# A change to a kernel

A Trainium2 kernel in raw Bass. Each change is traced through the code before it is run; then its result is given, and at the end why.

## The inputs

The reference program's inputs, by name, type and shape:

~~~text
x: float32 [3125, 64]
src: int32 [100000]
dst: int32 [100000]
edge_attr_128: float32 [100000, 128]
edge_attr_64: float32 [100000, 64]
edge_type_32: int32 [100000]
L0_gnn_relation_weight: float32 [32, 64, 64]
L0_gnn_res_w1: float32 [64, 64]
L0_gnn_res_w2: float32 [64, 64]
L2_gnn_W_f: float32 [256, 64]
L2_gnn_b_f: float32 [64]
L2_gnn_W_s: float32 [256, 64]
L2_gnn_b_s: float32 [64]
L3_gnn_W1l: float32 [64, 320]
L3_gnn_b1l: float32 [320]
L3_gnn_W1r: float32 [64, 320]
L3_gnn_b1r: float32 [320]
L3_gnn_att1: float32 [5, 64]
L3_gnn_bias1: float32 [64]
L3_gnn_W2l: float32 [64, 320]
L3_gnn_b2l: float32 [320]
L3_gnn_W2r: float32 [64, 320]
L3_gnn_b2r: float32 [320]
L3_gnn_att2: float32 [5, 64]
L3_gnn_bias2: float32 [64]
L3_gnn_Wfc: float32 [64, 64]
L3_gnn_bfc: float32 [64]
~~~

## The kernel

This version passes the check below. Parts that the changes do not touch are left out, as marked.

~~~python
from contextlib import ExitStack, contextmanager
import concourse.bass as bass
from concourse import mybir
P = 128
N, D = 3125, 64
E = 100000
R = 32
H = 5
HD = H * D
DE = 128
NB = N // 125
NR = P * NB
# ... lines 13 to 21 left out
CH = EP // CS
WD = 5
# ... lines 24 to 31 left out
EG = 4
CW = P * EG
NC = EP // CW
WN = NB
NWIN = N // WN
WC = WN * H
LP, LQ = 108, 3
LS = LP * LQ
U = 6
# ... lines 41 to 46 left out
KC = 12
# ... lines 48 to 50 left out
JX = J + XC
NK = JX // KC
# ... lines 53 to 66 left out
        self.eng, self.sem, self.n, self.turn = eng, sem, 0, None
# ... lines 68 to 73 left out
    def wait(self, at=None):
# ... lines 75 to 79 left out
        self.before, self.each, self.turn = self.n, each, i * each
# ... lines 81 to 83 left out
        self.turn = None
class Space:
    used = {}
# ... lines 87 to 98 left out
    def own(self, name):
        used = Space.used
        used[name] = used.get(name, 0) + 1
# ... lines 102 to 135 left out
        made = s.sem("made")
# ... lines 137 to 209 left out
def first_tables(nc, g, a):
# ... lines 211 to 215 left out
    with phase(nc) as t:
# ... lines 217 to 237 left out
        first_i, first = t.sb("first_i", [CH // 7, 7], i32), t.sb("first", [CH // 7, 7])
# ... lines 239 to 244 left out
        before = t.sb("before", [P, max(SQ, PT) + 1, J], bf16)
# ... lines 246 to 250 left out
        loaded, made, dve, cols, wide, spread, cols_turned, taken, rows_in, grouped, group_out = (
            t.sem(n) for n in ("loaded", "made", "dve", "cols", "wide", "spread", "cols_turned", "taken", "rows_in",
                               "grouped", "group_out"))
# ... lines 254 to 469 left out
class Tiles:
    GS = 4
    NG = (TS + GS - 1) // GS
    RING = 3
    FIRST = 3
# ... lines 475 to 481 left out
        self.numbers, self.unit = s.sb("lane_numbers", [P, 2, P], bf16), s.sb("unit", [P, P], bf16)
# ... lines 483 to 487 left out
        self.stored = [s.sem(f"tile_stored{k}") for k in range(tiles)]
# ... lines 489 to 497 left out
    def dve_begin(self, c, v, lane):
# ... lines 499 to 504 left out
        v.tensor_copy(self.unit[:, :], self.g.ident[:, :]).then_inc(self.rows_made, 1)
        c.link(v.memset(self.cols[:, :, :, :, :], -1.0))
        v.wait_ge(self.spread, 2)
    def pe_begin(self, pe):
        pe.wait_ge(self.rows_made, 3)
        for e in range(2):
            pe.transpose(self.iota[:, e * (P // 2):(e + 1) * (P // 2), :].rearrange("p w e -> p (w e)"), self.numbers[:, e, :],
                         self.unit[:, :]).then_inc(self.spread, 1)
        pe.sem_inc(self.counted, self.NG)
    def products(self, pe, i, r, n):
        NG, GS, k, tile = self.NG, self.GS, int(n >= self.FIRST), i * self.tiles + r
# ... lines 516 to 526 left out
    def act_begin(self, act):
        act.sem_inc(self.moved, self.RING)
        for k in range(self.tiles):
            act.sem_inc(self.stored[k], 16)
    def move(self, act, i, r, n):
        tile, m = i * self.tiles + r, min(self.GS, TS - n * self.GS)
        if n == 0:
            act.wait_ge(self.stored[r], i * 16 + 16)
# ... lines 535 to 537 left out
    def store(self, sp, i, r):
# ... lines 539 to 541 left out
        sp.dma_start(self.g.adj[at, :], self.tile[:, r].rearrange("p a c -> p (a c)")).then_inc(self.stored[r], 16)
    def sp_end(self, sp, turns):
        for r in range(self.tiles):
            sp.wait_ge(self.stored[r], (turns + 1) * 16)
def relation_rows(nc, g, a):
# ... lines 547 to 549 left out
    TB = 3
# ... lines 551 to 554 left out
    with phase(nc) as s:
# ... lines 556 to 562 left out
        got = [[s.pool_sem(g, 2 * k + e) for e in range(2)] for k in range(2)]
# ... lines 564 to 571 left out
        with nc.Block() as block:
# ... lines 573 to 582 left out
                def turn(i, first, last):
                    for k in range(2):
                        x = i * 2 + k
                        base = nc.values_load_multi_w_load_instructions(
                            g.pair_base[0:1, bass.ds(x * M, M)], engines=[mybir.EngineType.SP], min_val=0, max_val=NR // PN - BP,
                            skip_runtime_bounds_check_because="bounded where the table is made")[1]
                        for m in range(M):
                            n = k * M + m
                            sp.wait_ge(paired, batch(i, n) + 1)
                            sp.dma_start(window[:, n % 2], blocks[:, bass.ds(base[m], BP), 0:D]).then_inc(window_in[n % 2], 16)
                            if m == 2:
                                if not (last and k == 1):
                                    sp.wait_ge(hot_ready, x * M + 1)
                                    load_locs(x + 1, 1 - k)
                            if n == 2 and not first:
                                tiles.store(sp, i - 1, 2)
                            if n == 7:
                                tiles.store(sp, i, 0)
                            if n == 12:
                                tiles.store(sp, i, 1)
                            if m == 4 and not (first and k == 0):
                                store_runs(x - 1, 1 - k)
# ... lines 605 to 615 left out
            def _(pool):
                pool.iota(lane_i[:, :], pattern=[[1, 1]], base=-1, channel_multiplier=-1).then_inc(numbered, 1)
                for x in range(NCH):
# ... lines 619 to 621 left out
                    for j in range(K):
                        if j % (K // M) == 0:
                            pool.wait_ge(paired, x * M + j // (K // M) + 1)
                        pool.indirect_dma_start(rows[:, k, j, :], None, g.hpx,
                                                bass.IndirectOffsetOnAxis(g.hpST[:, x * K + j:x * K + j + 1], 0)).then_inc(got[k][j // KH], 16)
# ... lines 627 to 648 left out
            def _(act):
# ... lines 650 to 662 left out
                def store_rows(i, k, m):
                    e, part = divmod(m, 2)
                    at, here = bass.ds((i * 2 + k) * K + e * KH, KH), rows[:, k, e * KH:(e + 1) * KH, part * D:(part + 1) * D]
                    if part == 0:
                        act.wait_ge(got[k][e], i * (16 * KH) + 16 * KH)
# ... lines 668 to 670 left out
                def turn(i, first, last):
                    for n in range(2 * M):
                        k, m = divmod(n, M)
                        if n + 1 < 2 * M:
                            pair_hots(i, n + 1)
                        elif not last:
                            pair_hots(i + 1, 0)
                        for r, part in parts_at[n]:
                            tiles.move(act, i, r, part)
                        if m < 4 and k == 0 and not first:
                            store_rows(i - 1, 1, m)
                        if m < 4 and k == 1:
                            store_rows(i, 0, m)
# ... lines 684 to 716 left out
                def turn(i, last):
                    for n in range(2 * M):
                        runs(i, n)
                        if n in UNIT_AT and not (last and UNIT_AT[n][0] == TB):
                            r, half = UNIT_AT[n]
                            tiles.one_hots(c, v, i * TB + r, half)
# ... lines 723 to 731 left out
def relation_scores(nc, g):
    B, HK = 4, K // 2
    TURNS = NCH // B
    with phase(nc) as s:
# ... lines 736 to 746 left out
        made, dve, degrees, total, before, sq, sqd = (
            s.sem(n) for n in ("made", "dve", "degrees", "total", "before", "sq", "sqd"))
        each = lambda name: [s.sem(f"{name}{k}") for k in range(B)]
        z_in, ef_in, t_in = (each(n) for n in ("z_in", "ef_in", "t_in"))
        summed, tanh, scaled, reduced, scored, turned, moved, stored, back = (
            s.sem(n) for n in ("summed", "tanh", "scaled", "reduced", "scored", "turned", "moved", "stored", "back"))
# ... lines 753 to 759 left out
        with nc.Block() as block:
            @block.sync
            def _(sp):
# ... lines 763 to 771 left out
                sp.dma_start(g.score_rows[0].rearrange("(q r e) -> r q e", q=CQ, e=CE), rows[:, :, :]).then_inc(stored, 16)
                sp.wait_ge(stored, 16)
                sp.dma_start(g.score[:, 0, :], g.score_rows[0].rearrange("(p j) -> p j", p=P)).then_inc(back, 16)
                sp.wait_ge(back, 16)
# ... lines 776 to 789 left out
                def turn(i, last):
                    for k in range(B):
                        x = i * B + k
                        act.wait_ge(summed, x + (B + 1))
                        act.activation(ef[:, k], ef[:, k], ACT.Tanh).then_inc(tanh, 1)
                        if not last:
                            load_dst(act, mybir.EngineType.Activation, x + B, k, HK)
# ... lines 797 to 835 left out
                def turn(i, last):
                    for k in range(B):
                        if k + 1 < B:
                            add(i, k + 1)
                        elif not last:
                            add(i + 1, 0)
                        if not last:
                            count(i + 1, k)
                        reduce(i, k)
# ... lines 845 to 920 left out
def carry_over(nc, g, s, heads, first, last, out, combine):
# ... lines 922 to 928 left out
    ready, turned, scanned, back, chain = (s.sem(f"carry_{n}") for n in ("ready", "turned", "scanned", "back", "chain"))
    with nc.Block() as block:
        @block.vector
        def _(v):
# ... lines 933 to 945 left out
            v.wait_ge(back, 1)
            c.link(v.tensor_copy(out, pt[:, :, 0:heads]))
        @block.tensor
        def _(pe):
            pe.transpose(ps[0:heads, 0, :], last, g.ident[:, :])
            pe.transpose(ps[0:heads, 1, :], first, g.ident[:, :]).then_inc(turned, 1)
            pe.wait_ge(scanned, 1)
            pe.transpose(pt[:, 0, 0:heads], left[0:heads, 0:P], g.ident[0:heads, 0:heads])
            pe.transpose(pt[:, 1, 0:heads], right[0:heads, 1:P + 1], g.ident[0:heads, 0:heads]).then_inc(back, 1)
# ... lines 955 to 1018 left out
class Sums:
    def __init__(self, g, s, queue_sems):
# ... lines 1021 to 1025 left out
        self.free, self.stored = [s.sem(f"free{k}") for k in range(2)], queue_sems
# ... lines 1027 to 1047 left out
    def turn(self, act, i, k):
        act.wait_ge(self.scanned, i * 2 + k + 3)
        act.wait_ge(self.free[k], i + 1)
        act.activation(self.run[:, k], self.sums[:, k].rearrange("p c j -> p j c"), ACT.Copy).then_inc(self.ready, 1)
    def store(self, eng, i, k):
        eng.wait_ge(self.ready, i * 2 + k + 3)
        eng.dma_start(self.g.scanned[0:EP, :].rearrange("(p j) c -> p (j c)", p=P)[:, bass.ds((i * 2 + k) * (K * D), K * D)],
                      self.run[:, k].rearrange("p j c -> p (j c)")).then_inc(self.stored[k], 16)
    def store_all(self, eng):
        for k in range(2):
            eng.sem_inc(self.free[k], 1)
        with eng.Fori(0, NCH // 2) as i:
            for k in range(2):
                self.store(eng, i, k)
                eng.wait_ge(self.stored[k], i * 16 + 16)
                eng.sem_inc(self.free[k], 1)
def weighted_sums(nc, g):
    with phase(nc) as s:
# ... lines 1066 to 1068 left out
        got = [s.sem(f"got{k}") for k in range(2)]
        dve_c, weighted, relaid, firsts = s.sem("dve_c"), s.sem("weighted"), s.sem("relaid"), s.sem("firsts")
        with nc.Block() as block:
            @block.sync
            def _(sp):
                with sp.Fori(0, NCH // 2) as i:
                    for k in range(2):
                        sp.wait_ge(relaid, i * 2 + k + 1)
                        sp.dma_start(rows[:, k].rearrange("p j c -> p (j c)"),
                                     g.x_src[0:EP, :].rearrange("(p j) c -> p (j c)", p=P)[:, bass.ds((i * 2 + k) * (K * D), K * D)]
                                     ).then_inc(got[k], 16)
            @block.vector
            def _(v):
                c = Chain(v, dve_c)
                sums.dve_begin(c, v)
                def weigh(i, k):
                    c.link(v.tensor_copy(ws[:, k, :], g.score[:, 0, bass.ds((i * 2 + k) * K, K)]))
                    v.wait_ge(got[k], i * 16 + 16)
# ... lines 1087 to 1102 left out
                def turn(i, last):
                    weigh(i, 1)
                    scan(i, 0)
                    if not last:
                        weigh(i + 1, 0)
                    scan(i, 1)
# ... lines 1109 to 1130 left out
                def turn(i, last):
                    relay(i, 1)
                    sums.turn(act, i, 0)
                    if not last:
                        relay(i + 1, 0)
                    sums.turn(act, i, 1)
# ... lines 1137 to 1143 left out
class StartRows:
    PARTS, FIRST = 16, 5
# ... lines 1146 to 1159 left out
class NodeSums:
# ... lines 1161 to 1163 left out
        self.part, self.carried = s.sb("part", [P, NB, D]), s.sb("carried", [P, 2, D])
# ... lines 1165 to 1185 left out
    def add(self, v):
        v.wait_ge(self.got_e, 16 * NB)
        v.wait_ge(self.kept, len(self.groups))
        v.tensor_tensor(self.out[:, :, :], self.out[:, :, :], self.part[:, :, :], ALU.add).then_inc(self.chain, 1)
# ... lines 1190 to 1289 left out
        turned, ready, made, evac = (s.sem(n) for n in ("turned", "ready", "made", "evac"))
# ... lines 1291 to 1293 left out
                def turn(b):
                    if b >= 2:
                        pe.wait_ge(ready, b - 1)
                    for n in range(S):
                        last = pe.transpose(psT[:, b % 2, n * P:(n + 1) * P], srcs[n][:, b, :], g.ident[:, :])
                    last.then_inc(turned, 1)
# ... lines 1300 to 1397 left out
        self.loaded, self.made, self.dve = t.sem("groups_in"), t.sem("joins_made"), t.sem("joins_dve")
# ... lines 1399 to 1431 left out
def propagate(nc, g, y, joins, dinv2, steps):
    B, T = 3, 6
# ... lines 1434 to 1436 left out
    with phase(nc) as s:
# ... lines 1438 to 1442 left out
        tile_in, product, stored = several("tile_in", T), several("product", T), several("stored", B)
        summed, join_in, joined, kept, scaled, high, trimmed, low, split, done = (
            s.sem(n) for n in ("summed", "join_in", "joined", "kept", "scaled", "high", "trimmed", "low", "split", "y_done"))
        got = [s.pool_sem(g, q) for q in range(WD)]
        chunk = lambda q: slice(q * CB, (q + 1) * CB)
        at = lambda step, i, k: (step * TURNS + i) * T + k
        with nc.Block() as block:
# ... lines 1450 to 1494 left out
            def _(v):
                v.sem_inc(summed, B)
                for step in range(steps):
# ... lines 1498 to 1504 left out
                    for q in range(WD):
                        if step:
                            v.wait_ge(got[q], step * 16)
# ... lines 1508 to 1522 left out
                for q in range(WD):
                    v.wait_ge(got[q], steps * 16)
# ... lines 1525 to 1527 left out
            def _(act):
                for k in range(B):
                    act.sem_inc(stored[k], 16)
                for step in range(steps):
# ... lines 1532 to 1538 left out
                    with act.Fori(0, TURNS) as i:
                        for k in range(T):
# ... lines 1541 to 1543 left out
                            act.wait_ge(stored[k % B], (i * (T // B) + (step * TURNS * (T // B) + k // B)) * 16 + 16)
                            act.activation(run[:, k % B, :], psR[0:TC, k % B, 0:D], ACT.Copy).then_inc(kept, 1)
                            act.wait_ge(kept, at(step, i, k) + 1)
                            act.dma_start(g.step_rows[bass.ds((i * T + k) * TC, TC), :], run[:, k % B, :]).then_inc(stored[k % B], 16)
            @block.gpsimd
            def _(pool):
                for step in range(steps):
                    for k in range(B):
                        pool.wait_ge(stored[k], ((step + 1) * (NT // B) + 1) * 16)
                    for q in range(WD):
                        pool.indirect_dma_start(y[0:NW // WD, q * WD:(q + 1) * WD, :].rearrange("p b c -> p (b c)"), None,
                                                g.step_rows.rearrange("(s d) c -> s (d c)", d=WD),
                                                bass.IndirectOffsetOnAxis(g.last_step[:, q:q + 1], 0)).then_inc(got[q], 16)
                for q in range(WD):
                    pool.wait_ge(got[q], steps * 16)
def add_norm(nc, g, terms, first=None):
# ... lines 1560 to 1574 left out
def put_nodes(nc, g, h, a, w1, w2, b3, ones3):
    G = b3.shape[1] // (2 * D)
    with phase(nc) as s:
        row, low = s.sb("bias_row", [1, G * 2 * D]), s.sb("low", [1, 3, G * 2 * D], bf16)
        put, sent, got = s.sem("put"), s.pool_sem(g, 0), s.pool_sem(g, 1)
        w_in, b_in, moved, chain, split = (s.sem(n) for n in ("w_in", "b_in", "b_moved", "b_chain", "b_split"))
        with nc.Block() as block:
# ... lines 1582 to 1598 left out
            def _(pool):
# ... lines 1600 to 1603 left out
                pool.indirect_dma_start(g.row_start[:, :], None, g.table,
                                        bass.IndirectOffsetOnAxis(g.row0[:, 0:1], 0)).then_inc(got, 16)
                pool.wait_ge(got, 16)
                pool.wait_ge(sent, 16 * NB)
            @block.vector
            def _(v):
# ... lines 1610 to 1612 left out
                v.wait_ge(b_in, G * 32)
# ... lines 1614 to 1618 left out
def gated_convolution(nc, g, a):
    G = 4
    NG = K // G
    SPR = 4
    with phase(nc) as s:
# ... lines 1624 to 1632 left out
        sums = Sums(g, s, [s.sem(f"stored{k}") for k in range(2)])
# ... lines 1634 to 1637 left out
        LEAD = 4
        got = [s.pool_sem(g, e) for e in range(LEAD)]
        dve_c = s.sem("dve_c")
        turned, both_out, made, logs, low, sig, chained, multiplied = (
            s.sem(n) for n in ("turned", "both_out", "made", "logs", "low", "sig", "chained", "multiplied"))
        grp = lambda i, k, n: i * (2 * NG) + (k * NG + n + 1)
        ahead = 2 * NG
        with nc.Block() as block:
            @block.sync
            def _(sp):
# ... lines 1648 to 1658 left out
                def turn(i, last):
                    load_edges(i, 0)
                    load_starts(i, 1)
                    load_edges(i, 1)
                    if not last:
                        load_starts(i + 1, 0)
                    sums.store(sp, i, 0)
                    sp.wait_ge(sums.stored[0], i * 16 + 16)
                    sp.sem_inc(sums.free[0], 1)
# ... lines 1668 to 1672 left out
            def _(pool):
                for n in range(NCH * NG):
                    x, m = divmod(n, NG)
                    pool.wait_ge(turned, ahead + max(n - LEAD + 1, 0))
                    for j in range(m * G, (m + 1) * G):
                        pool.indirect_dma_start(both[:, x % 2, j, D:2 * D], None, g.table,
                                                bass.IndirectOffsetOnAxis(g.srcI[:, x * K + j:x * K + j + 1], 0)
                                                ).then_inc(got[n % LEAD], 16)
            @block.tensor
            def _(pe):
# ... lines 1683 to 1685 left out
                def turn(i, odd):
                    for n in range(2 * NG + 1):
                        if n < 2 * NG:
                            k, m = divmod(n, NG)
                            if m == 0:
                                pe.wait_ge(spread[k], i * 2 + (odd + 2))
                            at = odd * (2 * NG) + n
                            pe.wait_ge(got[at % LEAD], i * (4 * NG // LEAD * LANDED) + (at // LEAD + 1) * LANDED)
                            pe.wait_ge(both_out, grp(i * 2 + odd, 0, n))
                            for j in range(G):
                                last = pe.transpose(psB[:, n % 2, j, :], both[:, k, m * G + j, :], g.ident[:, :])
                            last.then_inc(turned, 1)
                        if n >= 1:
                            q = n - 1
                            k, m = divmod(q, NG)
                            if m == 0:
                                pe.wait_ge(loaded_e[k], i * 32 + (odd * 16 + 16))
                            pe.wait_ge(both_out, grp(i * 2 + odd, 0, q) + 2)
                            pe.wait_ge(logs, grp(i * 2 + odd, 0, max(q - 4, -1)) + 1)
                            pe.wait_ge(low, grp(i * 2 + odd, 0, max(q - 4, -1)) + 1)
                            pe.matmul(psZ[:, q % 4].rearrange("p j c -> p (j c)"), ones3[:, :], b3[:, :], start=True,
                                      stop=False, skip_group_check=True)
                            for j in range(G):
                                pe.matmul(psZ[:, q % 4, j, :], bothT[:, q % 2, j, :], w1[:, :], start=False, stop=False,
                                          skip_group_check=True)
                                last = pe.matmul(psZ[:, q % 4, j, :], eaT[:, k, m * G + j, :], w2[:, :], start=False, stop=True,
                                                 skip_group_check=True)
                            last.then_inc(made, 1)
# ... lines 1714 to 1717 left out
            def _(act):
# ... lines 1719 to 1722 left out
                act.sem_inc(sums.stored[1], 16)
                def turn(i, first):
                    for n in range(2 * NG + 2):
                        if n == 4 and not first:
                            sums.turn(act, i - 1, 1)
                            sums.store(act, i - 1, 1)
                        if n == NG + 5:
                            sums.turn(act, i, 0)
                            act.wait_ge(sums.stored[1], i * 16 + 16)
                            act.sem_inc(sums.free[1], 1)
                        if n < 2 * NG:
                            act.wait_ge(turned, grp(i, 0, n) + ahead)
                            act.wait_ge(made, grp(i, 0, n) + (ahead - 2))
                            act.activation(bothT[:, n % 2], psB[:, n % 2], ACT.Copy).then_inc(both_out, 1)
                        if 1 <= n <= 2 * NG:
                            q = n - 1
                            act.wait_ge(made, grp(i, 0, q) + ahead)
                            if q >= 4:
                                act.wait_ge(low, grp(i, 0, q - 4) + 1)
                            act.activation(la[:, q % 4], psZ[:, q % 4], ACT.Abs).then_inc(chained, 1)
                            act.wait_ge(chained, i * (4 * NG) + 2 * q + 1)
                            act.activation(la[:, q % 4], la[:, q % 4], ACT.Exp, scale=-1.0).then_inc(chained, 1)
                            act.wait_ge(chained, i * (4 * NG) + 2 * q + 2)
                            act.activation(la[:, q % 4], la[:, q % 4], ACT.Ln, bias=1.0).then_inc(logs, 1)
                        if n >= 2:
                            q = n - 2
                            act.wait_ge(low, grp(i, 0, q) + 1)
                            act.activation(gate[:, q % 4], gate[:, q % 4], ACT.Exp).then_inc(sig, 1)
# ... lines 1751 to 1755 left out
                act.wait_ge(sums.stored[1], (NCH // 2 + 1) * 16)
            @block.vector
            def _(v):
# ... lines 1759 to 1764 left out
                def spread_starts(i, k, part, parts):
# ... lines 1766 to 1769 left out
                    end = scan_columns(v, both[:, k], starts[:, k], both[:, 1 - k, K - 1, 0:D], cont_row,
                                       D * part // parts, D * (part + 1) // parts)
                    if part == parts - 1:
                        c.link(end)
                        v.sem_inc(spread[k], 1)
                def multiply(i, q):
# ... lines 1776 to 1780 left out
                    v.tensor_tensor(sums.msg[:, k, :, m * G:(m + 1) * G].rearrange("p c g -> p g c"), core[:, q % 2], gate[:, q % 4],
# ... lines 1782 to 1785 left out
                def turn(i, last):
                    for n in range(2 * NG + 3):
                        if 0 <= n - 1 < SPR:
                            spread_starts(i, 1, n - 1, SPR)
                        if 0 <= n - NG - 1 < SPR and not last:
                            spread_starts(i + 1, 0, n - NG - 1, SPR)
                        if n >= 3:
                            multiply(i, n - 3)
                        if 1 <= n <= 2 * NG:
                            q = n - 1
                            v.wait_ge(logs, grp(i, 0, q) + 1)
                            if q >= 2:
                                v.wait_ge(multiplied, grp(i, 0, q - 2))
                            v.scalar_tensor_tensor(gate[:, q % 4], psZ[:, q % 4, :, 0:D], 0.0, la[:, q % 4, :, 0:D],
                                                   ALU.min, ALU.subtract)
                            v.scalar_tensor_tensor(core[:, q % 2], psZ[:, q % 4, :, D:2 * D], 0.0, la[:, q % 4, :, D:2 * D],
                                                   ALU.max, ALU.add).then_inc(low, 1)
                spread_starts(0, 0, 0, 1)
                before = c.n
                with v.Fori(0, NCH // 2 - 1) as i:
# ... lines 1806 to 1853 left out
def window_steps(g, a, t, psW, psT):
    first_i, first = t.sb("wfirst_i", [NC // 2, 2], i32), t.sb("wfirst", [NC // 2, 2])
# ... lines 1856 to 1858 left out
    before = t.sb("wbefore", [LP, LQ, NC], bf16)
    step, ch, chI = t.sb("wstep", [LP, LQ]), t.sb("wch", [LP, LQ]), t.sb("wchI", [LP, 2, LQ], i32)
    raw, loc = t.sb("wraw", [LP, LQ, CW], i32), t.sb("wloc", [LP, LQ, CW])
    loaded, made, dve, spread, wide, chosen, rows_in, ready, turned, kept, back = (
        t.sem(n) for n in ("loaded", "made", "dve", "spread", "wide", "chosen", "rows_in", "ready", "turned", "kept", "back"))
    got = t.pool_sem(g, 2)
    def sync(sp):
# ... lines 1866 to 1872 left out
        sp.dma_start(g.steps[0:1, :, :].rearrange("o n s -> o (n s)"),
                     g.step_table.rearrange("(o n) s -> o (n s)", o=1)).then_inc(back, 16)
        sp.wait_ge(back, 16)
# ... lines 1876 to 1880 left out
    def gather(pool):
        pool.wait_ge(chosen, 1)
        for q in range(LQ):
            pool.indirect_dma_start(raw[:, q, :], None, a["dst"].rearrange("(c e) -> c e", e=CW),
                                    bass.IndirectOffsetOnAxis(chI[:, 0, q:q + 1], 0)).then_inc(got, 16)
        pool.wait_ge(got, LQ * 16)
# ... lines 1887 to 1898 left out
    def vector(v):
# ... lines 1900 to 1906 left out
        c.link(v.tensor_copy(first[:, :], first_i[:, :]))
        c.link(v.tensor_scalar(first[:, :], first[:, :], 1.0 / WN, -0.48, ALU.mult, ALU.add))
        c.link(v.tensor_scalar(first[:, :], first[:, :], WHOLE, -WHOLE, ALU.add, ALU.add))
        c.link(v.tensor_tensor(diag[:, :, :], first[:, :].unsqueeze(2).to_broadcast([NC // 2, 2, NC // 2]),
# ... lines 1911 to 1936 left out
def edge_tables(g, a, t, psP, psT):
# ... lines 1938 to 1946 left out
    part = t.sb("epart", [P, 1])
# ... lines 1948 to 1952 left out
    made, dve, src_in, dst_in, summed, totals = (t.sem(n) for n in ("made", "dve", "src_in", "dst_in", "summed", "totals"))
    upto_out, upto_in, parted, counted, chosen, rows_in, ready, turned, tab, back = (
        t.sem(n) for n in ("upto_out", "upto_in", "parted", "counted", "chosen", "rows_in", "ready", "turned", "tab", "back"))
    got = t.pool_sem(g, 3)
# ... lines 1957 to 1960 left out
    def sync(sp):
# ... lines 1962 to 1972 left out
        sp.dma_start(g.firsts[0:1, :], g.first_tab.rearrange("(o n) -> o n", o=1)).then_inc(back, 16)
        sp.wait_ge(back, 16)
# ... lines 1975 to 1981 left out
    def gather(pool):
        pool.wait_ge(chosen, 1)
        pool.indirect_dma_start(dstX_i[:, :], None, a["dst"].rearrange("(c e) -> c e", e=CE),
                                bass.IndirectOffsetOnAxis(cx_i[:, 0:1], 0)).then_inc(got, 16)
        pool.indirect_dma_start(srcX_i[:, :], None, a["src"].rearrange("(c e) -> c e", e=CE),
                                bass.IndirectOffsetOnAxis(cx_i[:, 0:1], 0)).then_inc(got, 16)
        pool.wait_ge(got, 32)
# ... lines 1989 to 2003 left out
    def vector(v):
# ... lines 2005 to 2007 left out
        c.link(v.tensor_copy(part[:, :], part_i[:, :]))
        c.mark(v.tensor_scalar(g.node_lane[:, :], part[:, :], 1.0, None, ALU.add))
# ... lines 2010 to 2037 left out
        c.link(v.tensor_scalar(is_le[:, :], upto[:, :], part[0:XC, 0:1], None, ALU.is_le))
# ... lines 2039 to 2042 left out
        c.link(v.tensor_tensor(nth[:, :], part[0:XC, :], ex[:, :], ALU.subtract))
# ... lines 2044 to 2061 left out
        c.link(v.tensor_copy(homeX_i[:, :], homeX[:, :]))
        v.sem_inc(ready, 1)
        v.wait_ge(turned, 3)
        c.mark(v.tensor_copy(g.srcT[:, J:JX], psT[:, 4, 0:XC]))
        c.link(v.tensor_scalar(inside[:, :], psT[:, 4, XC:2 * XC], 0.0, None, ALU.is_ge))
        c.link(v.scalar_tensor_tensor(g.mask[:, J:JX], psT[:, 4, XC:2 * XC], float(WR), inside[:, :], ALU.is_lt, ALU.mult))
    return load, sync, prepare, gather, tensor, vector
def gat_edges(nc, g, h, selfs):
    G, SLOTS, TB = 4, 3, 3
    TURN = 2 * KC
    NG = TURN // G
    KS = TURN // SLOTS
    GS = KS // G
    batches = [range(b, min(b + 4, NB)) for b in range(0, NB, 4)]
    SB = 5
    ST = NB // SB
    HALF = NG // 2
    SELF = [(0, 3), (3, SB)]
    EACH = NG + len(SELF)
    EARLY = [(0, n) for n in range(HALF)] + [(1, 0)] + [(0, n) for n in range(HALF, NG)] + [(1, 1)]
    LATE = [(0, n) for n in range(NG)]
    MORE = ST * len(SELF)
    assert NK % 4 == 0 and SB * ST == NB and KC // G == HALF and EACH % 2 == 0 and KS * SLOTS == TURN and GS * G == KS and KC % G == 0
    with phase(nc) as s:
        stage = s.sb("stage_i", [P, SLOTS, KS], i32)
        rows, near = s.sb("rows_p", [P, SLOTS, KS, TR]), s.sb("near", [WR, KC * CE], bf16)
        parts = s.sb("parts_r", [WR, NWR, ZH])
        locs, hot = s.sb("locs", [WR, 2, KC * CE], u8), s.sb("hot_t", [WR, 2, KC * CE])
        lz = s.sb("lz", [P, 2, G, ZH])
        tab, hT = s.sb("tab_rows", [P, TB, ZH]), s.sb("hT", [P, NR])
        psZ = s.ps("psZ", [P, 2, G, 512])
        slots = lambda name, n: [s.sem(f"{name}{k}") for k in range(n)]
        locs_in, tab_put = slots("locs_in", 2), slots("tab_put", TB)
        used, stored, index_in = (slots(n, SLOTS) for n in ("slot_used", "stored", "index_in"))
        got = [s.pool_sem(g, k) for k in range(SLOTS)]
        staged, put = s.sem("staged"), s.sem("x_put")
        hot_made, made, added, prod, scored, neared = (s.sem(n) for n in ("hot_made", "made", "added", "prod", "scored", "neared"))
        padded, n_turned, n_source, n_dest = (s.sem(n) for n in ("padded", "n_turned", "n_source", "n_dest"))
        hT_by, tab_by, parts_by = ([s.sem(f"{name}_{e}") for e in ("act", "dve")] for name in ("hT", "tab", "parts"))
        joined = s.sem("weights_joined")
        edge = lambda i, n: i * NG + (n + 1)
        unit = lambda i, n, early: (i * EACH if early else i * NG + MORE) + (n + 1)
        flat = lambda t: t.rearrange("k h c -> k (h c)")
        pick = lambda at: nc.values_load_multi_w_load_instructions(
            g.firsts[0:1, bass.ds(at, KC)], engines=[mybir.EngineType.PE], min_val=0, max_val=NWR - 1,
# ... lines 2107 to 2112 left out
        with nc.Block() as block:
            @block.sync
            def _(sp):
                sp.dma_start(g.node_rows.rearrange("(p b) c -> p b c", b=NB)[:, :, ZH:TR], h[:, :, :]).then_inc(put, 16)
                for k in range(SLOTS):
                    sp.dma_start(stage[:, k, :], g.srcT[:, k * KS:(k + 1) * KS]).then_inc(index_in[k], 16)
# ... lines 2119 to 2121 left out
                def load_locs(i, k):
                    sp.wait_ge(hot_made, i * 2 + k + 1)
                    sp.dma_start(locs[:, k, :], g.loc_rows[bass.ds((i * 2 + k) * KC, KC), :].rearrange("j e -> (j e)").partition_broadcast(WR)
                                 ).then_inc(locs_in[k], 16)
                def load_index(i, k):
                    at = bass.ds(i * TURN + k * KS, KS)
                    sp.dma_start(stage[:, k, :], g.srcT[:, at]).then_inc(index_in[k], 16)
                def store(i, k, last):
                    sp.wait_ge(got[k], i * (16 * KS) + 16 * KS)
                    if not last:
                        load_index(i + 1, k)
                    sp.dma_start(g.x_src.rearrange("(j p) c -> p j c", p=P)[:, bass.ds(i * TURN + k * KS, KS), :],
                                 rows[:, k, :, ZH:TR]).then_inc(stored[k], 16)
                load_locs(0, 0)
                with sp.Fori(0, NK // 2 - 1) as i:
                    load_locs(i, 1)
                    store(i, 0, False)
                    store(i, 1, False)
                    load_locs(i + 1, 0)
                    store(i, 2, False)
                load_locs(NK // 2 - 1, 1)
                for k in range(SLOTS):
                    store(NK // 2 - 1, k, True)
                for k in range(SLOTS):
                    sp.wait_ge(stored[k], 16 * (NK // 2) + 16)
            @block.gpsimd
            def _(pool):
                for k in range(SLOTS):
                    pool.sem_inc(stored[k], 16)
                    pool.sem_inc(used[k], 1)
                pool.wait_ge(put, 16)
                for k in range(TB):
                    pool.wait_ge(tab_put[k], 16 * ((NWR + TB - 1 - k) // TB))
                with pool.Fori(0, NK // 4) as i:
                    for part in range(2 * SLOTS):
                        turn, k = i * 2 + part // SLOTS, part % SLOTS
                        pool.wait_ge(index_in[k], turn * 16 + 16)
                        pool.wait_ge(used[k], turn + 1)
                        pool.wait_ge(stored[k], turn * 16 + 16)
                        pool.sem_inc(staged, 1)
                        for j in range(KS):
# ... lines 2163 to 2169 stand in the diff
                    for e in range(2):
                        if share(n, e):
                            pe.wait_ge(by[e], share(n, e))
                pe.sem_inc(made, EACH)
                for t, bs in enumerate(batches):
                    if t >= 4:
                        copied(hT_by, t - 3)
                    for b in bs:
                        last = pe.transpose(psZ[0:D, 1, t % 4, (b - bs.start) * P:(b - bs.start + 1) * P], h[:, b, :], g.ident[:, :])
                    last.then_inc(n_turned, 1)
                copied(hT_by, len(batches))
                pe.wait_ge(padded, 2)
                for w in range(NWR):
                    if w >= 4:
                        copied(tab_by, w - 3)
                    pe.matmul(psZ[:, 0, w % 4, 0:ZH], hT[:, w * WR:(w + 1) * WR], flat(g.wA[:, :, :]),
                              start=True, stop=True).then_inc(n_source, 1)
                for w in range(NWR):
# ... lines 2188 to 2194 left out
                def turn(i, early):
                    for n, (kind, m) in enumerate(EARLY if early else LATE):
                        if kind:
                            lo, hi = SELF[m]
                            if m == 0:
                                pe.wait_ge(joined, 1)
                            pe.wait_ge(prod, unit(i, n, early))
                            for b in range(lo, hi):
                                last = pe.matmul(psZ[:, n % 2, b - lo, 0:ZH], hT[:, i * SB + b:NR:NB], flat(g.wB[:, :, :]),
                                                 start=True, stop=True)
                            last.then_inc(made, 1)
                            continue
                        k, c = divmod(m, HALF)
                        if c == 0:
                            at = pick((i * 2 + k) * KC)
                            pe.wait_ge(hot_made, i * 2 + k + 3)
                        pe.wait_ge(prod, unit(i, n, early))
                        for j in range(G):
                            col = c * G + j
                            last = pe.matmul(psZ[:, n % 2, j, 0:ZH], hot[:, k, col * CE:(col + 1) * CE],
                                             parts[:, bass.ds(at[col], 1), :].rearrange("p o c -> p (o c)"),
                                             start=True, stop=True)
                        last.then_inc(made, 1)
                for i in range(ST):
                    turn(i, True)
                with pe.Fori(ST, NK // 2) as i:
                    turn(i, False)
            @block.scalar
            def _(act):
# ... lines 2224 to 2235 left out
                def turn(i, early):
                    for k in range(2):
                        act.wait_ge(locs_in[k], i * 16 + 16)
                        act.wait_ge(hot_made, i * 2 + k + 2)
                        act.activation(near[:, :], locs[:, k, :], ACT.Abs, bias=g.node_lane[:, 0:1], scale=-1.0).then_inc(neared, 1)
                        act.wait_ge(neared, i * 2 + k + 1)
                        if early:
                            act.wait_ge(made, i * EACH + (EARLY.index((0, k * HALF + HALF - 1)) + 1))
                        else:
                            act.wait_ge(made, i * NG + (MORE + EACH - NG + (k + 1) * HALF))
                        act.activation(hot[:, k, :], near[:, :], ACT.Relu, bias=1.0, scale=-1.0).then_inc(hot_made, 1)
                with act.Fori(0, ST) as i:
                    turn(i, True)
                with act.Fori(ST, NK // 2) as i:
                    turn(i, False)
            @block.vector
            def _(v):
# ... lines 2253 to 2271 left out
                def add(i, n, m, early):
                    slot, at = divmod(m, GS)
                    here = psZ[:, n % 2, :, 0:ZH]
                    v.wait_ge(made, unit(i, n, early) + EACH)
                    if at == 0:
                        v.wait_ge(got[slot], i * (16 * KS) + 16 * KS)
                    v.tensor_tensor(here, here, rows[:, slot, at * G:(at + 1) * G, 0:ZH], ALU.add).then_inc(added, 1)
                def product(i, n, kind, m, early):
                    size = G
                    if kind:
                        size = SELF[m][1] - SELF[m][0]
                        v.wait_ge(made, unit(i, n, early) + EACH)
                    else:
                        v.wait_ge(added, edge(i, m))
                        if m % GS == GS - 1:
                            v.sem_inc(used[m // GS], 1)
                    v.wait_ge(scored, unit(i, n, early))
                    weigh(lz[:, n % 2, 0:size, :], psZ[:, n % 2, 0:size, 0:ZH], size).then_inc(prod, 1)
                def reduce(i, n, kind, m, early):
                    size = G
                    if kind:
                        lo, hi = SELF[m]
                        size = hi - lo
                        out = selfs[:, bass.ds(i * SB + lo, size), :]
                    else:
                        out = g.sj[:, :, bass.ds(i * TURN + m * G, G)].rearrange("p h j -> p j h")
                    v.wait_ge(prod, unit(i, n, early) + 2)
                    v.tensor_reduce(out, lz[:, n % 2, 0:size, :].rearrange("p g (h c) -> p g h c", c=ZC), X, ALU.add).then_inc(scored, 1)
                def turn(i, early):
                    order = EARLY if early else LATE
                    for n, (kind, m) in enumerate(order):
                        if not kind:
                            add(i, n, m, early)
                        if n:
                            reduce(i, n - 1, *order[n - 1], early)
                        product(i, n, kind, m, early)
                    reduce(i, len(order) - 1, *order[-1], early)
                v.sem_inc(scored, 2)
                with v.Fori(0, ST) as i:
                    turn(i, True)
                with v.Fori(ST, NK // 2) as i:
                    turn(i, False)
                v.wait_ge(scored, (NK // 2) * NG + MORE + 2)
def gat_peaks(nc, g):
    PIECES = 2 * H
    with phase(nc) as s:
# ... lines 2318 to 2321 left out
        with phase(nc) as t:
# ... lines 2323 to 2326 left out
            stored, back = ([t.sem(f"{n}{h}") for h in range(H)] for n in ("e_stored", "e_back"))
            with nc.Block() as block:
# ... lines 2329 to 2332 left out
                def _(v):
# ... lines 2334 to 2339 left out
                    for h in range(H):
                        v.wait_ge(back[h], 16)
# ... lines 2342 to 2347 left out
                def _(pe):
# ... lines 2349 to 2353 left out
                    for n in range(PIECES):
                        h, part = divmod(n, 2)
                        if n >= 4:
                            pe.wait_ge(moved, n - 3)
                        for q in range(4 * part, min(4 * part + 4, CQ)):
# ... lines 2359 to 2363 left out
                def _(act):
# ... lines 2365 to 2368 left out
                    for n in range(PIECES):
                        h, part = divmod(n, 2)
                        lo, hi = (0, 4) if part == 0 else (4, CQ)
# ... lines 2372 to 2375 left out
                def _(sp):
                    def load(h):
                        sp.wait_ge(stored[h], 16)
                        sp.dma_start(g.score[:, h, :], g.score_rows[h].rearrange("(p j) -> p j", p=P)).then_inc(back[h], 16)
                    for h in range(H):
                        sp.wait_ge(moved, 2 * h + 2)
                        sp.dma_start(g.score_rows[h].rearrange("(q r e) -> r q e", q=CQ, e=CE), rowsE[:, h]).then_inc(stored[h], 16)
# ... lines 2383 to 2385 left out
                    for h in range(H):
                        sp.wait_ge(back[h], 16)
# ... lines 2388 to 2429 left out
def gat_sums(nc, g, acc, peak):
    PIECE, AHEAD, OWN = 28, 2, 4
    with phase(nc) as s:
        xs, aw = s.sb("xs", [P, 2, U, EG, 80]), s.sb("aw", [P, 2, U, EG * H])
        weights = s.sb("weights", [P, NC, EG * H])
        A, part = s.sb("A", [P, 2, U * EG, WC]), s.sb("part_w", [D + 1, 2, U * WC])
# ... lines 2436 to 2444 left out
        assert NC % PIECE == 0 and 2 * U * AHEAD <= PIECE
# ... lines 2446 to 2453 left out
        with nc.Block() as block:
            @block.sync
            def _(sp):
# ... lines 2457 to 2460 left out
                def turn(i):
                    at = pick(mybir.EngineType.SP, 0, i * (2 * U))
                    for k in range(2):
                        sp.wait_ge(stepped[k], i + 1)
                        for j in range(OWN):
                            load_x(sp, k, j, at[k * U + j])
# ... lines 2467 to 2471 left out
                with sp.Fori(1, turns) as i:
                    turn(i)
            @block.scalar
            def _(act):
# ... lines 2476 to 2480 left out
                def copy(i, k):
# ... lines 2482 to 2484 left out
                    act.activation(part[:, k, 4 * WC:U * WC], ps[0:D + 1, k, 1, 0:(U - 4) * WC], ACT.Copy).then_inc(copied, 1)
                def turn(i, first):
                    at = pick(mybir.EngineType.Activation, 0, i * (2 * U))
                    for k in range(2):
                        lay(i * 2 + k, k, at)
                        if first:
                            continue
                        copy(i - 1, k)
                        for j in range(OWN, U):
                            load_x(act, k, j, at[k * U + j])
# ... lines 2495 to 2509 left out
            def _(pool):
# ... lines 2511 to 2514 left out
                def turn(i):
                    at = pick(mybir.EngineType.Pool, 1, i * (2 * U))
                    for k in range(2):
                        pool.wait_ge(copied, i * 2 + k + 3)
                        for j in range(U):
                            here = acc[0:D + 1, bass.ds(at[k * U + j], WC)]
                            pool.wait_ge(added, i * (2 * U) + k * U + (j + 2 * U))
                            pool.tensor_tensor(here, here, part[:, k, j * WC:(j + 1) * WC], ALU.add).then_inc(added, 1)
# ... lines 2523 to 2561 left out
                def turn(i, last):
                    for k in range(2):
                        weigh(i, k)
                        if not (last and k == 1):
                            v.wait_ge(weighed, i * 2 + k + 2)
                            mark(i * 2 + k + 1, 1 - k)
# ... lines 2568 to 2572 left out
def gat_output(nc, g, acc, peak, selfs, out):
    BANKS, RING, LAG = 8, 4, 2
    with phase(nc) as s:
        den, w = s.sb("den", [P, NB, H]), s.sb("w_node", [P, 4, NB, H])
        prod, own, part = s.sb("prod", [P, RING, HD]), s.sb("own", [P, RING, HD]), s.sb("part", [P, NB, D])
# ... lines 2578 to 2580 left out
        turned, cleared, chain, ready, exped, made, weighed = (
            s.sem(n) for n in ("den_in", "cleared", "chain", "ready", "exped", "made", "weighed"))
# ... lines 2583 to 2674 left out
def build(nc, a, out):
    Space.used = {}
# ... lines 2677 to 2698 left out
    with g.ctx:
# ... lines 2700 to 2744 left out
        with phase(nc) as s:
# ... lines 2746 to 2758 left out
            stored = s.sem("out_stored")
            with nc.Block() as block:
                @block.sync
                def _(sp):
                    sp.dma_start(out.rearrange("(p b) d -> p b d", b=NB), g.x[0:N // NB, :, :]).then_inc(stored, 16)
                    sp.wait_ge(stored, 16)
# ... lines 2765 to 2792 left out
~~~

## The check

Each version is built for the chip and then run in the instruction-level simulator with its race detector on. The run must end, and the outputs must be finite and agree with the reference within bounds. A version can fail by a data race, a semaphore race, a deadlock, NaN or inf, wrong values, a read of memory that it has not written, or a refusal by the build. The simulator fills memory that was never written with NaN and refuses most reads of bytes that still belong to an earlier tile.

## Change 1, to the kernel above

~~~diff
--- before.py
+++ after.py
@@ -2163,7 +2163,7 @@
                             pool.indirect_dma_start(rows[:, k, j, :], None, g.node_rows,
                                                     bass.IndirectOffsetOnAxis(stage[:, k, j:j + 1], 0)).then_inc(got[k], 16)
                         if part % 2:
-                            pool.wait_ge(got[k], turn * (16 * KS) + 16 * KS)
+                            pool.wait_ge(got[k], turn * (16 * KS) + 16 * (KS - 2))
             @block.tensor
             def _(pe):
                 def copied(by, n):
~~~

### Trace

1. The diff has one hunk, in the gpsimd block of `gat_edges`. Under `if part % 2:` the wait on `got[k]` drops from `turn * (16 * KS) + 16 * KS` to `turn * (16 * KS) + 16 * (KS - 2)`. It touches the semaphores `got[0..2]`. The gathers behind it write `rows[:, k, j, :]` and read `stage[:, k, j:j + 1]`. No shape, bank or allocation changes.

2. Constants: `KC = 12`, so `TURN = 24`. With `SLOTS = 3`, `KS = 8`. Each part issues eight `pool.indirect_dma_start(rows[:, k, j, :], ...)`, each with `.then_inc(got[k], 16)`, so one part adds 128. The new threshold adds 96, which is six of the eight.

3. First trip, i = 0.
 - Part 0: turn 0, k = 0, no wait.
 - Part 1: turn 0, k = 1, waits got[1] >= 96 (was 128).
 - Part 2: k = 2, no wait.
 - Part 3: turn 1, k = 0, waits got[0] >= 128 + 96 = 224 (was 256).
 - Part 5: turn 1, k = 2, waits got[2] >= 224.

 Middle trip, i = 3: part 1 has turn 6 and waits 768 + 96 = 864 (was 896). Part 3 has turn 7 and waits 896 + 96 = 992 (was 1024). The last trip has the same form. No threshold exceeds what has been issued, so the wait always ends and adds no deadlock.

4. Could the vector engine read rows that have not landed? `add` waits `v.wait_ge(got[slot], i * (16 * KS) + 16 * KS)`, the full count, at the first group of each slot. For slot 1, turn 0 that is 128, and every gather of the slot has landed by then. `store` on SP has the same full wait before it reads `rows[:, k, :, ZH:TR]`. The data reads do not rest on Pool's wait.

5. Could `stage[:, k]` be overwritten while the last two gathers still use it? `load_index(i + 1, k)` follows `sp.wait_ge(got[k], i * (16 * KS) + 16 * KS)`. All eight gathers are complete at that point, so the index buffer is safe.

6. Could turn 1's gathers into slot k overlap turn 0's last two? Pool waits `index_in[k] >= turn * 16 + 16` first. For turn 1 that is 32, and its second increment comes from `load_index(1, k)`, issued after SP saw got[k] >= 128. `used[k]` and `stored[k]` guard the reads of rows. The same chain means that when turn 1's increments begin, got[k] stands at exactly 128, so increments of two turns never mix. At the end, SP's last `store` waits the full count for every slot, so no gather outlives the block unobserved.

7. That leaves the wait itself: which increments make 96? At part 1 the eight gathers on got[1] are issued back to back, with nothing between them that waits for completion. All may be in flight together. The Trainium skill's page on DMA says that SWDGE uses engines that finish independently, each posting +1. It also says that two DMAs in flight on one semaphore make an intermediate count ambiguous, since a later DMA's early completions fill it.

8. So 96 of 128 can come from gathers j = 0..5, from j = 2..7, or from +1s spread over all eight. Does the single Pool queue remove the choice? The same page denies an order of completion across the 16 engines and gives only the full increment as proof of landing. The old value, 128, was the sum of everything issued on got[1], and only one set of increments could meet it. The new one is met by different sets. Nothing printed between the j-th gather and the wait closes this.

9. Does the surrounding code depend on partial counts elsewhere? `relation_rows` gives its two halves their own semaphores, `got[k][j // KH]`. `gated_convolution` uses `got[n % LEAD]`, and its groups are kept apart through `turned`. `put_nodes` waits `sent` at 16 * NB. These printed places wait whole sets. That supports the reading without proving what the detector does.

10. Is there a resource effect? The wait also throttles Pool's outstanding descriptors. Up to two gathers per waited part may now remain behind it, 2 * 128 row transfers. The ring's capacity is not printed, so no failure is claimed from it.

11. Weighing: data, index reuse and progress all close on the full waits in `add`, `store` and `load_index`, so finite wrong values or a hang are unlikely. The fault is the partial wait on a semaphore shared by eight gathers in flight, met in the first trip at part 1. The forecast is a semaphore race. What could spare it is a detector that treats gathers of one Pool queue as completing in order, in which case the version would pass.

Verdict before the run: it fails with a semaphore race (chance of passing: 26 in 100).

### Result

The version failed with a semaphore race.

~~~text
SemaphoreRace: Pool (I-19322) waits for semaphore $101 pool_dma1 >= 96, which can be met by Pool (I-19293) (incremented it to 16), Pool (I-19296) (incremented it to 32), Pool (I-19299) (incremented it to 48), Pool (I-19302) (incremented it to 64), Pool (I-19305) (incremented it to 80), Pool (I-19308) (incremented it to 96) and also by Pool (I-19299) (incremented it to 48), Pool (I-19302) (incremented it to 64), Pool (I-19305) (incremented it to 80), Pool (I-19308) (incremented it to 96), Pool (I-19311) (incremented it to 112), Pool (I-19314) (incremented it to 128): on hardware the wait may pass after either.
~~~

## Trying a fix

Steps 7 and 8 found it: `pool_dma1` is `got[1]`, and its 96 comes from j = 0..5 or, as the message's second list has it, j = 2..7. The repair must place the wait before the last two gathers are issued, keeping them outstanding.

~~~diff
--- before.py
+++ after.py
@@ -2161,8 +2161,8 @@
                         pool.sem_inc(staged, 1)
                         for j in range(KS):
+                            if part % 2 and j == KS - 2:
+                                pool.wait_ge(got[k], turn * (16 * KS) + 16 * (KS - 2))
                             pool.indirect_dma_start(rows[:, k, j, :], None, g.node_rows,
                                                     bass.IndirectOffsetOnAxis(stage[:, k, j:j + 1], 0)).then_inc(got[k], 16)
-                        if part % 2:
-                            pool.wait_ge(got[k], turn * (16 * KS) + 16 * (KS - 2))
             @block.tensor
             def _(pe):
~~~

At the wait in part 1 only six gathers have been issued on `got[1]`, so 96 needs all six; the last two are ordered after the wait. Later turns start from a full count through `index_in`. The full waits in `add` and `store` stay. Up to two gathers still outlast each waited part, as the change intended. The remaining risk is a limit on outstanding gathers that the first fault hid, which looks small. Chance of passing: 90 in 100.

The patched version passed the check.

The run confirms that the six-gather wait passes the check with two more gathers issued behind it; the patched version was not run on a chip. The patch cures the fault: 96 now needs every increment issued on `got[1]` by then. It gives up the overlap of the last two gathers of a waited part with its first six. The text before the run said that the repair must place the wait there; that is too strict, since a semaphore of their own for the last two gathers, with the waits on `got` adjusted, would also leave only one set for the wait (not run). The other printed waits on `got` need no mending.

## Why change 1 failed

The rule comes from the Trainium skill's page on DMA: the engines finish independently, and an intermediate count does not say which bytes landed. Before the change the wait asked for the sum of every increment issued so far on its semaphore, so only one set could meet it.

On a chip the wait may indeed pass with gathers unfinished. No printed reader of `rows` or rewrite of `stage` relies on it: `add` and `store` wait for full counts, and `load_index` follows the latter. Only Pool's pacing weakens. Whether the descriptor ring tolerates that is unclear (not run), because its capacity is not printed.

The trace in hindsight. The forecast was right, and by the right cause. Steps 7 and 8 decided it.

Step 10 is false: "Up to two gathers per waited part may now remain behind it, 2 * 128 row transfers". Only 32 increments are missing, but they may be spread: 12 engines with all 8 posts give 96 while 4 engines have posted none, so all eight gathers may be incomplete. In the patched version the bound of two does hold, since the wait then covers all that was issued before it on its semaphore.

Step 9 says that the printed places wait whole sets. For `gated_convolution` and `put_nodes` that is not shown, because the value of `LANDED` and the lines that increment `sent` are not printed. Step 11 counts `load_index` among the full waits, but it holds no wait on `got`; the wait stands before it in `store`.

The result settles step 11's doubt: when it judges such a wait, this detector does not take the increments of gathers of one Pool queue as landing in order. Ring capacity on a chip stays open, as it rests on lines not printed.

To carry over. When a change lowers a wait on a DMA semaphore, compare the new value with the sum of all increments that may have arrived there by then. Below that sum, different sets can meet it, unless increments that the engine has already waited for meet it, or each increment left out of the count is ordered after the wait or after the increments that the wait counts. Full waits in the data readers do not remove that race.
